# A change to a kernel

A Trainium2 kernel in raw Bass. Each change is traced through the code before it is run; then its result is given, and at the end why.

## The inputs

From the reference program:

~~~python
kernel_name = 'mk_vit_tower_cls_d2_tok_img4096_r4_eeacc0'
~~~

The reference program's inputs, by name, type and shape:

~~~text
x: float32 [32, 128, 64, 2]
cls_tok: float32 [1, 1, 1024]
L0_tok_log_dt: float32 [128, 2]
L0_tok_Lambda: float32 [64, 2]
L0_attn_Wqk_w: float32 [256, 1024]
L0_attn_Wqk_b: float32 [256]
L0_attn_Wv_w: float32 [128, 1024]
L0_attn_Wv_b: float32 [128]
L0_attn_Wo_w: float32 [1024, 128]
L0_attn_Wo_b: float32 [1024]
L0_ffn_W_org: float32 [1024, 1024]
L0_ffn_lora_down: float32 [8, 1024, 64]
L0_ffn_lora_up: float32 [8, 64, 1024]
L0_ffn_lora_keys: float32 [8, 128]
L0_ffn_Wq: float32 [128, 1024]
L1_attn_eta: float32 [1]
L1_ffn_gamma: float32 [1024]
L1_ffn_beta: float32 [1024]
L1_ffn_w1: float32 [1024, 1024]
L1_ffn_b1: float32 [1024]
L1_ffn_w3: float32 [1024, 1024]
L1_ffn_b3: float32 [1024]
~~~

## The kernel

This version passes the check below. Parts that the changes do not touch are left out, as marked.

~~~python
from contextlib import ExitStack
import math
import concourse.bass as bass
from concourse import mybir
F32 = mybir.dt.float32
BF16 = mybir.dt.bfloat16
I32 = mybir.dt.int32
F16 = mybir.dt.float16
ALU = mybir.AluOpType
ACT = mybir.ActivationFunctionType
X = mybir.AxisListType.X
P = 128
B, T, N, D = 32, 128, 64, 1024
KT = D // P
HEADS, HD = 8, 16
KEYS = T + 1
EXPERTS, RANK = 8, 64
RT = EXPERTS * RANK // P
LN_EPS = 1e-5
MAGIC = 12582912.0
QMAX = 127.0
CHUNKS, WIDTH = 4, 256
GROUP = 8
# ... lines 24 to 26 left out
X_SCALE, W_TOP, U_SCALE = 256.0, 32000.0, 2.0 ** -10
# ... lines 28 to 36 left out
        if name not in self.found:
            self.found[name] = self.nc.alloc_semaphore(f"{self.phase}_{name}")
        return self.found[name]
def after(eng, sem, count):
    if not isinstance(count, int) or count > 0:
        eng.wait_ge(sem, count)
def capped(count):
# ... lines 44 to 62 stand in the diff
        def sb(name, shape, dt=F32):
            return ctx.enter_context(nc.sbuf_tensor(name, shape, dt))
        def ps(name, shape):
            return ctx.enter_context(nc.psum_tensor(name, shape, F32))
        W = sb("tok_w", [P, T, B])
        Wswap = sb("tok_wswap", [P, T, B])
        A1 = sb("tok_a1", [P, T, CHUNKS])
# ... lines 70 to 74 left out
        with ExitStack() as sub:
            def tmp(name, shape, dt=F32):
                return sub.enter_context(nc.sbuf_tensor(name, shape, dt))
# ... lines 78 to 91 left out
            pt = [sub.enter_context(nc.psum_tensor(f"tok_pt{i}", [P, 4, T], F32)) for i in range(2)]
            sub_s = Sems(nc, sub, "toks")
            with nc.Block() as block:
# ... lines 95 to 115 left out
                def _(pe):
                    pe.wait_ge(sub_s["ident"], 2)
                    pe.wait_ge(sub_s["xn"], 64)
                    for j in range(16):
# ... lines 120 to 123 left out
                        src = (xn if j < 8 else xs)
# ... lines 125 to 153 left out
                    def go(ins):
                        count[0] += 1
                        ins.then_inc(sub_s["dve"], 1)
                        dve.wait_ge(sub_s["dve"], count[0])
# ... lines 158 to 246 left out
        stage = [sb(f"tok_st{i}", [P, GROUP, WIDTH]) for i in range(2)]
# ... lines 248 to 294 left out
                def exps(i, turn, odd):
                    act.wait_ge(s["arg"], i + 1)
                    act.activation(arg[odd][:], arg[odd][:], ACT.Exp).then_inc(s["exp"], 1)
# ... lines 298 to 317 left out
                def store(i, turn, odd):
                    sp.wait_ge(s["staged"], i + 1)
                    for a in range(CHUNKS):
                        sp.dma_start(x0_dram[:, bass.ds(i * GROUP, GROUP), a * WIDTH:(a + 1) * WIDTH],
                                     stage[odd][a * B:(a + 1) * B]).then_inc(s[f"stored{odd}"], 16)
# ... lines 323 to 325 left out
def transpose_tile(pe, out, src, ident, rows=P):
    for kt in range(KT):
        last = pe.transpose(out[:, kt, :rows], src[:, kt * P:(kt + 1) * P], ident[:rows, :rows])
    return last
def norm_stats(dve, s, tag, done, src, st, mv, ve, tick):
    rows = src.shape[0]
    dve.bn_stats(st[:rows, 0, :], src[:, 0:D // 2])
    dve.bn_stats(st[:rows, 1, :], src[:, D // 2:D]).then_inc(s[tag + "_bn"], 1)
    dve.wait_ge(s[tag + "_bn"], done + 1)
    finish_stats(dve, s, tag, done, st, mv, ve, tick, rows)
def finish_stats(dve, s, tag, done, st, mv, ve, tick, rows=P):
# ... lines 337 to 339 left out
    dve.tensor_scalar(ve[:rows, :], mv[:rows, 1:2], LN_EPS, None, ALU.add).then_inc(s[tag + "_ve"], 1)
class Chain:
    def __init__(self, eng, sem):
        self.eng, self.sem, self.count = eng, sem, 0
# ... lines 344 to 347 left out
def weight_phase(nc, w, ident, dram):
    with ExitStack() as ctx:
        s = Sems(nc, ctx, "wt")
        def sb(name, shape, dt=F32):
            return ctx.enter_context(nc.sbuf_tensor(name, shape, dt))
        flat = [sb(f"wt_flat{i}", [P, D]) for i in range(5)]
        small = sb("wt_keys", [EXPERTS, P])
# ... lines 355 to 357 left out
        sc = {m: sb(f"wt_sc{m}", [P, 1]) for m in ("w1", "w3")}
# ... lines 359 to 369 left out
        with nc.Block() as block:
            @block.sync
            def _(sp):
                def load(i, turn, odd):
                    after(sp, s["org_t"], i - 1)
                    after(sp, s["w3_q"], i - 1)
                    rows = bass.ds(i * P, P)
                    for m in ("org", "w1", "w3"):
                        sp.dma_start(raw[m, odd][:], dram[m][rows, :]).then_inc(s[f"raw{odd}"], 16)
# ... lines 379 to 476 left out
def attend_phase(nc, w, ident, carried, dram):
    with ExitStack() as ctx:
        def sb(name, shape, dt=F32):
            return ctx.enter_context(nc.sbuf_tensor("at_" + name, shape, dt))
        def ps(name, shape):
            return ctx.enter_context(nc.psum_tensor("at_" + name, shape, F32))
        SC = HD ** 0.5 * HEADS ** 0.5
        bo = sb("bo", [P, D])
        bv = sb("bv", [P, HEADS, HD])
        bqk = sb("bqk", [P, 2])
        mask = sb("mask", [P, HEADS])
        mhalf = sb("mhalf", [P, 1])
        qc = sb("qc", [P, 1])
        kc = sb("kc", [P, 1])
        vc = sb("vc", [P, HEADS, HD + 1])
        qcbd = sb("qcbd", [P, HEADS])
        kcbd = sb("kcbd", [P, HEADS])
        vall = sb("vall", [P, B, HD + 1, HEADS])
        sct = sb("sct", [P, B, HEADS])
        mean = sb("mean", [P, KT, B])
        st, mv, tick = sb("st", [P, 2, 6]), sb("mv", [P, 2]), sb("tick", [P, 1])
        ve, rstd = sb("ve", [P, 1]), sb("rstd", [P, 1])
        st1, mv1 = sb("st1", [P, 2, 6]), sb("mv1", [P, 2])
        ve1, rstd1 = sb("ve1", [P, 1]), sb("rstd1", [P, 1])
        ones = sb("ones", [P, 1])
# ... lines 502 to 511 stand in the diff
        qkv = ps("qkv", [P, 4, P])
        scores = ps("scores", [P, HEADS, P])
        small = ps("small", [P, 512])
        y = ps("y", [P, D])
# ... lines 516 to 521 stand in the diff
                    sp.dma_start(clsb[:], dram["cls"].rearrange("a b d -> (a b d)").partition_broadcast(P)).then_inc(s["cls"], 16)
                    sp.dma_start(bqk[:], dram["bqk"].rearrange("(h c) -> h c", c=2)).then_inc(s["in"], 16)
# ... lines 524 to 529 stand in the diff
                    pool.memset(mask[:], 1.0).then_inc(s["mask"], 1)
                    pool.wait_ge(s["mask"], 2)
                    pool.affine_select(out=mask[:], in_=mask[:], compare_op=ALU.is_ge, fill=0.0, base=0,
                                       pattern=[[-HD, HEADS]], channel_multiplier=1).then_inc(s["mask"], 1)
                    pool.wait_ge(s["mask"], 3)
                    pool.affine_select(out=mask[:], in_=mask[:], compare_op=ALU.is_ge, fill=0.0, base=HD - 1,
                                       pattern=[[HD, HEADS]], channel_multiplier=-1).then_inc(s["mask"], 1)
                    pool.wait_ge(s["ln_ve"], 1)
                    pool.tensor_tensor(rstd[:], ve[:], mhalf[:], ALU.pow).then_inc(s["rstd"], 1)
                @block.vector
                def _(dve):
# ... lines 541 to 550 left out
                    dve.tensor_scalar(xl[:], clsb[:], mv[:, 0:1], rstd[:], ALU.subtract, ALU.mult).then_inc(s["xl"], 1)
# ... lines 552 to 564 left out
                    dve.wait_ge(s["in"], 48)
                    dve.wait_ge(s["mask"], 4)
                    dve.wait_ge(s["ones"], 1)
                    dve.tensor_scalar(qc[:], qkv[:, 0, 0:1], bqk[:, 0:1], None, ALU.add)
                    dve.tensor_scalar(kc[:], qkv[:, 1, 0:1], bqk[:, 1:2], None, ALU.add)
                    dve.tensor_tensor(vc[:, :, 0:HD], qkv[:, 2, :].rearrange("p (h e) -> p h e", h=HEADS), bv[:],
                                      ALU.add).then_inc(s["c"], 1)
# ... lines 572 to 577 stand in the diff
                    pe.transpose(small[0:1, 0:P], wtop[:], ident[:]).then_inc(s["wrow"], 1)
                    pe.wait_ge(s["xl"], 1)
                    transpose_tile(pe, big, xl, ident).then_inc(s["t"], 1)
                    pe.wait_ge(s["wvec"], 1)
                    pe.matmul(small[:, 256:258], ones_row[:], wvec[:], start=True, stop=True).then_inc(s["wspread"], 1)
                    pe.wait_ge(s["xT"], 1)
                    for j, (name, swap) in enumerate((("wq", False), ("wk", False), ("wv", True))):
# ... lines 585 to 589 left out
                def _(act):
                    act.wait_ge(s["t"], 1)
                    act.activation(xT[:], big[:], ACT.Copy).then_inc(s["xT"], 1)
                    act.wait_ge(s["wscale"], 1)
                    act.activation(wpair[:, 0], w["wqkv"][:], ACT.Copy, scale=wscale[:, 0:1]).then_inc(s["whi"], 1)
        with ExitStack() as sub:
# ... lines 596 to 769 stand in the diff
                        dve.tensor_tensor(o2[:], small[:, 0:HEADS * (HD + 1)].rearrange("p (h e) -> p h e", h=HEADS),
                                          o1[:], ALU.add).then_inc(s["o2"], 1)
                        dve.wait_ge(s["o2"], b + 1)
                        dve.reciprocal(rs[:], o2[:, :, HD]).then_inc(s["rs"], 1)
# ... lines 774 to 832 stand in the diff
            s = Sems(nc, sub, "am")
            HB = T // HEADS
            z = sb2("z", [P, 2, KEYS])
            zs, zr = sb2("zs", [P, 2]), sb2("zr", [P, 2])
            ztop = sb2("ztop", [P, 2])
            ztmp = sb2("ztmp", [P, 2, KEYS])
            pc = sb2("pc", [P, 2, P])
# ... lines 840 to 847 left out
            x1c, t32 = (w["head"][:B, i, :] for i in range(2))
            xlc = sb2("xlc", [B, D])
            xlcT = sb2("xlcT", [P, KT, B])
            meanT = sb2("meanT", [P, KT, B])
            qr = sb2("qr", [P, B])
            sel = sb2("sel", [EXPERTS, RT, P])
# ... lines 854 to 860 stand in the diff
            top1, rtop = sb2("top1", [1, 3]), sb2("rtop", [1, 3])
            vec = sb2("vec", [1, 4])
            both, gdi, onesr = sb2("both", [1, 2]), sb2("gdi", [1, 1]), sb2("onesr", [1, P])
            with nc.Block() as block:
                @block.gpsimd
                def _(pool):
# ... lines 867 to 874 left out
                        pool.tensor_tensor(rstd[:B], ve[:B], mhalf[:B], ALU.pow).then_inc(s["rstd"], 1)
# ... lines 876 to 885 left out
                def _(pe):
# ... lines 887 to 910 left out
                    for half in range(2):
                        cols = slice(half * 512, half * 512 + 512)
# ... lines 913 to 926 left out
                    def base(half):
                        cols = slice(half * 512, half * 512 + 512)
# ... lines 929 to 946 left out
                    for half in range(2):
                        cols = slice(half * 512, half * 512 + 512)
# ... lines 949 to 961 left out
                @block.scalar
                def _(act):
                    act.wait_ge(s["zc"], 1)
                    for t in range(2):
                        last = act.activation(z[:, t, :], ztmp[:, t, :], ACT.Exp, accum_out=zs[:, t:t + 1])
                    last.then_inc(s["ze"], 1)
# ... lines 968 to 974 stand in the diff
                @block.vector
                def _(dve):
                    go = Chain(dve, s["dve"])
                    def largest(n):
                        first, end = FFN_PARTS[n]
                        dve.tensor_reduce(top[:, n:n + 1], w["raw"][:, first:end, :].rearrange("p s d -> p (s d)"),
# ... lines 981 to 999 left out
                    dve.tensor_copy(pcc[:].rearrange("p t r -> p (t r)"), y[0:1, 0:2 * P]).then_inc(s["pc"], 1)
# ... lines 1001 to 1035 left out
                    dve.tensor_copy(tick[:], ones[:]).then_inc(s["top"], 1)
# ... lines 1037 to 1062 left out
                    dve.tensor_copy(carried["scale"][:], scores[:, 4, 0:4])
def split_phase(nc, w, ident, carried, xc_dram):
    with ExitStack() as ctx:
        s = Sems(nc, ctx, "sp")
        def sb(name, shape, dt=F32):
            return ctx.enter_context(nc.sbuf_tensor("sp_" + name, shape, dt))
        scale = carried["scale"]
# ... lines 1070 to 1097 left out
def last_phase(nc, w, ident, carried, dram):
    with ExitStack() as ctx:
        def sb(name, shape, dt=F32):
            return ctx.enter_context(nc.sbuf_tensor("tw_" + name, shape, dt))
        def ps(name, shape, dt=F32):
            return ctx.enter_context(nc.psum_tensor("tw_" + name, shape, dt))
        rows = {n: sb("row_" + n, [P, D]) for n in ("gamma", "beta", "b1", "b3")}
        eta = sb("eta", [P, 1])
        mhalf = sb("mhalf", [P, 1])
        x1 = [sb(f"x1_{i}", [P, D]) for i in range(2)]
# ... lines 1108 to 1111 left out
        xT = [w["spare"][:, 0, :].bitcast(F16).rearrange("p (s k) -> p s k", k=P), sb("xT", [P, 2 * KT, P], F16)[:]]
# ... lines 1113 to 1118 left out
        qT, q2T = sb("qT", [P, KT, P], BF16), sb("q2T", [P, KT, P], BF16)
        st, mv, tick = sb("st", [P, 2, 6]), sb("mv", [P, 2]), sb("tick", [P, 1])
        st3, mv3 = sb("st3", [P, 2, 6]), sb("mv3", [P, 2])
        (ve, rstd, rp1, nbm, v3, s3, am, sx, inv, am2, sx2, inv2, low, rsum, rinv, es, gc) = (
            sb(n, [P, 1]) for n in ("ve", "rstd", "rp1", "nbm", "v3", "s3", "am", "sx", "inv", "am2", "sx2",
                                    "inv2", "low", "rsum", "rinv", "es", "gc"))
# ... lines 1125 to 1139 left out
        pt, turns = gram[:, 0:P], ubank[:].rearrange("p a b -> p (a b)")
# ... lines 1141 to 1168 left out
                    def load(b, turn, odd):
                        after(sp, s["x2_1"], b - 1)
                        sp.dma_start(x1[odd][:], dram["x1"][b]).then_inc(s[f"x1_{odd}"], 16)
# ... lines 1172 to 1192 left out
                    def store(b, turn, odd):
                        sp.wait_ge(s["o"], b + 1)
                        sp.dma_start(dram["out"][b, 1:, :] if isinstance(b, int) else
                                     dram["out"][bass.ds(b, 1), 1:, :].rearrange("a t d -> (a t) d"),
                                     ob[:]).then_inc(s["stored"], 16)
# ... lines 1198 to 1214 left out
                        def stage(b, turn, odd):
                            after(pe, s[f"x2_{half}"], b)
                            cols = slice(half * 512, half * 512 + 512)
                            for kt in range(first, end):
                                hi, lo = (w["pair"][:, kt, k, cols] for k in range(2))
                                pe.matmul(y[:, cols], xT[odd][:, kt, :], hi, start=(kt == 0), stop=False)
                                pe.matmul(y[:, cols], xT[odd][:, kt, :], lo, start=False, stop=False)
                                pe.matmul(y[:, cols], xT[odd][:, KT + kt, :], hi, start=False, stop=False)
# ... lines 1223 to 1242 left out
                    def turn_p(b, turn, odd):
                        pe.wait_ge(s["prob"], b + 1)
                        pe.wait_ge(s["pc3"], b + 1)
                        pe.wait_ge(s["um"], capped(b + 2))
                        pe.transpose(pt, prob[:, 0:P], ident[:]).then_inc(s["pt"], 1)
                        pe.transpose(turns[0:3, 0:P], pc3[:], ident[:])
                        pe.transpose(turns[0:1, P:2 * P], gc[:], ident[:]).then_inc(s["rowt"], 1)
# ... lines 1250 to 1297 left out
                    def high(b, turn, odd):
                        act.wait_ge(s["xm"], b + 1)
                        after(act, s["readt"], b)
                        after(act, s["xmT"], 16 * b)
                        act.activation(xmh, xm[:], ACT.Copy).then_inc(s["xmh"], 1)
# ... lines 1303 to 1310 left out
                    def exps(b, turn, odd):
                        act.activation(warm[:, 1:2], warm[:, 2:3], ACT.Exp)
                        act.wait_ge(s["low"], b + 1)
                        after(act, s["es"], b)
                        act.activation(prob[:], gram[:, 0:KEYS], ACT.Exp, bias=low[:], scale=-X_SCALE ** -2,
                                       accum_out=rsum[:])\
                           .then_inc(s["prob"], 1)
# ... lines 1318 to 1321 left out
                    def p_out(b, turn, odd):
                        act.wait_ge(s["pt"], b + 1)
                        act.activation(pTh[:], pt, ACT.Copy, scale=P_SCALE).then_inc(s["pTh"], 1)
# ... lines 1325 to 1345 left out
                        pool.tensor_tensor(rstd[:], ve[:], mhalf[:], ALU.pow).then_inc(s["rstd"], 1)
# ... lines 1347 to 1453 left out
                            dve.scalar_tensor_tensor(x2[:, cols], y[:, cols], carried["scale"][:, 3:4], x1[odd][:, cols],
                                                     ALU.mult, ALU.add).then_inc(s[f"x2_{half}"], 1)
# ... lines 1456 to 1556 left out
def tower_program(nc, x, cls_tok, log_dt, lam, wqk, bqk, wv, bv, wo, bo, worg, down, up, keys, wq, eta,
# ... lines 1558 to 1562 left out
    with ExitStack() as ctx:
        def sb(name, shape, dt=F32):
            return ctx.enter_context(nc.sbuf_tensor(name, shape, dt))
        ident = sb("ident", [P, P])
# ... lines 1567 to 1611 left out
~~~

## The check

Each version is built for the chip and then run in the instruction-level simulator with its race detector on. The run must end, and the outputs must be finite and agree with the reference within bounds. A version can fail by a data race, a semaphore race, a deadlock, NaN or inf, wrong values, a read of memory that it has not written, or a refusal by the build. The simulator fills memory that was never written with NaN and refuses most reads of bytes that still belong to an earlier tile.

## Change 1, to the kernel above

~~~diff
--- before.py
+++ after.py
@@ -44,19 +44,19 @@
     return min(count, B) if isinstance(count, int) else count
 def spread(ap, axis, shape):
     return ap.unsqueeze(axis).to_broadcast(shape)
-def pipeline(eng, stages, head, tail, total=B):
+def pipeline(eng, stages, head, tail, total=B, unroll=2):
     offsets = [offset for _, offset in stages]
-    def step(turn, odd, static):
+    def step(turn, k, static):
         for stage, offset in stages:
-            if not static or 0 <= 2 * turn + odd + offset < total:
-                stage(2 * turn + odd + offset, turn + (odd + offset) // 2, (odd + offset) % 2)
+            if not static or 0 <= unroll * turn + k + offset < total:
+                stage(unroll * turn + k + offset, turn + (k + offset) // unroll, (k + offset) % unroll)
     for i in range(-max(offsets), head):
-        step(i // 2, i % 2, True)
-    with eng.Fori(head // 2, tail // 2) as turn:
-        step(turn, 0, False)
-        step(turn, 1, False)
+        step(i // unroll, i % unroll, True)
+    with eng.Fori(head // unroll, tail // unroll) as turn:
+        for k in range(unroll):
+            step(turn, k, False)
     for i in range(tail, total - min(offsets)):
-        step(i // 2, i % 2, True)
+        step(i // unroll, i % unroll, True)
 def token_phase(nc, x, log_dt, lam_in, x0_dram, ident):
     with ExitStack() as ctx:
         s = Sems(nc, ctx, "tok")
@@ -502,10 +502,11 @@
         xl = sb("xl", [P, D])
         xT = sb("xT", [P, KT, P])
         pair16 = xT[:].rearrange("p a b -> p (a b)").bitcast(F16).rearrange("p (k a b) -> p k a b", k=2, a=KT)
-        xTh, xTl = pair16[:, 0], pair16[:, 1]
+        eo, kus, kb = sb("eo", [P, 2]), sb("kus", [P, 2]), sb("kb", [P, 2])
+        bo3, ones3 = sb("bo3", [3, D], BF16), sb("ones3", [3, P], BF16)
         wpair = sb("wpair", [P, 2, 3, KT, P], F16)
         unscale = sb("unscale", [P, 1])
-        mone, nb1 = sb("mone", [P, 1]), sb("nb1", [P, 1])
+        mone = sb("mone", [P, 1])
         wtop, wm, wvec = sb("wtop", [P, 1]), sb("wm", [1, 1]), sb("wvec", [1, 2])
         ones_row, wscale = sb("ones_row", [1, P]), sb("wscale", [P, 2])
         big = ps("big", [P, KT, P])
@@ -516,6 +517,8 @@
         with ExitStack() as sub:
             s = Sems(nc, sub, "ac")
             clsb = sub.enter_context(nc.sbuf_tensor("at_clsb", [P, D], F32))
+            piece = sub.enter_context(nc.sbuf_tensor("at_piece", [1, 3, D], BF16))
+            rest = sub.enter_context(nc.sbuf_tensor("at_rest", [1, D], F32))
             with nc.Block() as block:
                 @block.sync
                 def _(sp):
@@ -524,6 +527,10 @@
                     sp.dma_start(bv[:].rearrange("p h e -> p (h e)"), dram["bv"].partition_broadcast(P)).then_inc(s["in"], 16)
                     sp.dma_start(bo[:], dram["bo"].partition_broadcast(P)).then_inc(s["in"], 16)
                     sp.wait_ge(s["in"], 48)
+                    sp.wait_ge(s["pieces"], 1)
+                    for k in range(3):
+                        sp.dma_start(bo3[k:k + 1, :], piece[:, k, :]).then_inc(s["bo3"], 16)
+                    sp.wait_ge(s["bo3"], 48)
                 @block.gpsimd
                 def _(pool):
                     pool.memset(mhalf[:], -0.5).then_inc(s["mask"], 1)
@@ -572,6 +579,15 @@
                     dve.wait_ge(s["c"], 1)
                     dve.tensor_scalar(qcbd[:], mask[:], qc[:], None, ALU.mult)
                     dve.tensor_scalar(kcbd[:], mask[:], kc[:], None, ALU.mult)
+                    dve.memset(ones3[:], 1.0)
+                    go(dve.tensor_reduce(eo[:], mask[:].rearrange("p (a b) -> p b a", b=2), X, ALU.add))
+                    dve.tensor_scalar(kus[:], eo[:], unscale[:], None, ALU.mult)
+                    dve.tensor_scalar(kb[:], eo[:], bqk[:, 1:2], None, ALU.mult)
+                    go(dve.tensor_copy(piece[:, 0, :], bo[0:1, :]))
+                    go(dve.tensor_tensor(rest[:], bo[0:1, :], piece[:, 0, :], ALU.subtract))
+                    go(dve.tensor_copy(piece[:, 1, :], rest[:]))
+                    go(dve.tensor_tensor(rest[:], rest[:], piece[:, 1, :], ALU.subtract))
+                    dve.tensor_copy(piece[:, 2, :], rest[:]).then_inc(s["pieces"], 1)
                 @block.tensor
                 def _(pe):
                     pe.wait_ge(s["wtop"], 1)
@@ -596,174 +612,213 @@
             def sb2(name, shape, dt=F32):
                 return sub.enter_context(nc.sbuf_tensor("at_" + name, shape, dt))
             s = Sems(nc, sub, "at")
-            x0, xb = ([w["down"][:, 4 * n + 2 * i:4 * n + 2 * i + 2, :].rearrange("p a b -> p (a b)") for i in range(2)]
-                      for n in range(2))
+            RING = 4
+            x0 = [w["down"][:, 2 * k:2 * k + 2, :].rearrange("p a b -> p (a b)") for k in range(RING)]
             x1 = [w["up"][:, i, :] for i in range(2)]
             xl1 = w["up"][:, 2, :]
-            kbd = w["up"][:, 3, :].rearrange("p (h k) -> p h k", h=HEADS)
+            xp = w["up"][:, 3, :].bitcast(F16)
+            xh, xlow = xp[:, 0:D], xp[:, D:2 * D]
+            xTh, xTl = pair16[:, 0], pair16[:, 1]
             p = [sb2(f"p_{i}", [P, HEADS, KEYS]) for i in range(2)]
-            qT, kT = sb2("qT", [P, P]), sb2("kT", [P, P])
-            top, top2 = sb2("top", [P, HEADS]), sb2("top2", [P, HEADS])
+            qT = sb2("qT", [P, P])
+            kEO = sb2("kEO", [P, 2, P])
+            top, top2, ntop = sb2("top", [P, HEADS]), sb2("top2", [P, HEADS]), sb2("ntop", [P, HEADS])
             pT = sb2("pT", [P, HEADS, P])
             o1, o2 = sb2("o1", [P, HEADS, HD + 1]), sb2("o2", [P, HEADS, HD + 1])
             rs, rstd8 = sb2("rs", [P, HEADS]), sb2("rstd8", [P, 1])
             rstd18 = sb2("rstd18", [P, 1])
             xl1h, xl1l = ([w["head"][:, i, :].bitcast(F16)[:, k * D:(k + 1) * D] for i in range(2)] for k in range(2))
             ones16 = sb2("ones16", [P, 1], F16)
-            nb0, xscale = sb2("nb0", [P, 1]), sb2("xscale", [P, 1])
+            nb0, nb1 = sb2("nb0", [P, 1]), sb2("nb1", [P, 1])
             ao, aoT = sb2("ao", [P, P]), sb2("aoT", [P, P])
+            def stats(dve, tag, done, src, st, mv, ve):
+                dve.bn_stats(st[:, 0, :], src[:, 0:D // 2])
+                dve.bn_stats(st[:, 1, :], src[:, D // 2:D]).then_inc(s[tag + "_bn"], 1)
+                dve.wait_ge(s[tag + "_bn"], done + 1)
+                dve.memset(tick[:], 0.0)
+                dve.bn_aggr(mv[:], st[:]).then_inc(s[tag + "_mv"], 1)
+                dve.wait_ge(s[tag + "_mv"], done + 1)
+                dve.tensor_scalar(ve[:], mv[:, 1:2], LN_EPS, X_SCALE ** -2, ALU.add, ALU.mult).then_inc(s[tag + "_ve"], 1)
             with nc.Block() as block:
                 @block.sync
                 def _(sp):
-                    def load(b, turn, odd):
-                        after(sp, s["xl"], b - 1)
-                        after(sp, s["xb"], b - 1)
-                        sp.dma_start(x0[odd][:], dram["x0"][b]).then_inc(s[f"x0_{odd}"], 16)
-                    def store(b, turn, odd):
+                    def load(b, turn, k):
+                        after(sp, s["x1"], b - 3)
+                        sp.dma_start(x0[k][:], dram["x0"][b]).then_inc(s[f"x0_{k}"], 16)
+                    def turn_h(b, turn, k):
+                        sp.wait_ge(s["ones16"], 1)
+                        sp.wait_ge(s["xh"], b + 1)
+                        sp.wait_ge(s["xT_free"], b + 1)
+                        sp.dma_start_transpose(xTh, xh).then_inc(s["xTh"], 16)
+                    def turn_l(b, turn, k):
+                        sp.wait_ge(s["ones16"], 1)
+                        sp.wait_ge(s["xlow"], b + 1)
+                        sp.dma_start_transpose(xTl, xlow).then_inc(s["xTl"], 16)
+                    def store(b, turn, k):
                         sp.wait_ge(s["x1"], b + 1)
-                        sp.dma_start(dram["x1"][b], x1[odd][:]).then_inc(s[f"stored{odd}"], 16)
-                    def store_pair(b, turn, odd):
+                        sp.dma_start(dram["x1"][b], x1[k % 2][:]).then_inc(s[f"stored{k % 2}"], 16)
+                    def store_pair(b, turn, k):
                         sp.wait_ge(s["xl1l"], b + 1)
-                        sp.dma_start(dram["xp"][b], w["head"][:, odd, :].bitcast(F16)).then_inc(s[f"paired{odd}"], 16)
-                    pipeline(sp, [(load, 2), (store_pair, -3), (store, -2)], 6, 28)
+                        sp.dma_start(dram["xp"][b], w["head"][:, k % 2, :].bitcast(F16)).then_inc(s[f"paired{k % 2}"], 16)
+                    pipeline(sp, [(store, -2), (load, 2), (turn_h, 1), (turn_l, 1), (store_pair, -2)], 8, 28, unroll=RING)
                     for odd in range(2):
                         sp.wait_ge(s[f"stored{odd}"], 16 * (B // 2))
                         sp.wait_ge(s[f"paired{odd}"], 16 * (B // 2))
                 @block.tensor
                 def _(pe):
-                    def turn_x(b, turn, odd):
-                        pe.wait_ge(s["xl"], b + 1)
-                        after(pe, s["pT"], b - 1)
-                        transpose_tile(pe, big, xl, ident).then_inc(s["t"], 1)
-                    def values(b, turn, odd):
+                    def project(b, turn, k):
+                        pe.wait_ge(s["xTh"], 16 * (b + 1))
+                        pe.wait_ge(s["xTl"], 16 * (b + 1))
+                        after(pe, s["kv"], b)
+                        after(pe, s["mean"], b - 3)
+                        for j, swap in enumerate((False, False, True)):
+                            for kt in range(KT):
+                                wh, wl = wpair[:, 0, j, kt, :], wpair[:, 1, j, kt, :]
+                                xhi, xlo = xTh[:, kt, :], xTl[:, kt, :]
+                                products = ((xhi, wh), (xhi, wl), (xlo, wh)) if swap else ((wh, xhi), (wh, xlo), (wl, xhi))
+                                for n, (l, r) in enumerate(products):
+                                    last = pe.matmul(qkv[:, j, :], l, r, start=(kt == 0 and n == 0),
+                                                     stop=(kt == KT - 1 and n == 2))
+                        last.then_inc(s["qkv"], 1)
+                    def turn_p(b, turn, k):
+                        pe.wait_ge(s["p"], b + 1)
+                        after(pe, s["pT"], b)
+                        for h in range(HEADS):
+                            last = pe.transpose(big[:, h, :], p[k % 2][:, h, 0:P], ident[:])
+                        last.then_inc(s["pt"], 1)
+                    def pairs(b, part):
+                        for parity in range(2):
+                            for g in (part, part + 2):
+                                rows = slice(32 * g, 32 * g + 32)
+                                last = pe.matmul(scores[:, 2 * g + parity, :], qT[rows, :], kEO[rows, parity, :],
+                                                 start=True, stop=True)
+                        last.then_inc(s[f"s{part}"], 1)
+                    def score0(b, turn, k):
+                        pe.wait_ge(s["kv"], b + 1)
+                        after(pe, s["p"], b)
+                        pairs(b, 0)
+                        pe.matmul(small[:, 256:256 + HEADS], qT[:], kcbd[:], start=True, stop=True)
+                        for parity in range(2):
+                            last = pe.matmul(small[:, 264:264 + HEADS], kEO[:, parity, :], qcbd[:], start=(parity == 0),
+                                             stop=(parity == 1))
+                        last.then_inc(s["sc"], 1)
+                    def score1(b, turn, k):
+                        pe.wait_ge(s["s0"], b + 1)
+                        pairs(b, 1)
+                    def values(b, turn, k):
                         pe.wait_ge(s["pT"], b + 1)
                         for h in range(HEADS):
                             last = pe.matmul(small[:, h * (HD + 1):(h + 1) * (HD + 1)], pT[:, h, :],
                                              vall[:, bass.ds(b, 1), :, h].rearrange("p a e -> p (a e)"),
                                              start=True, stop=True)
                         last.then_inc(s["pv"], 1)
-                    def project(b, turn, odd):
-                        pe.wait_ge(s["xT"], b + 1)
-                        after(pe, s["kv"], b)
-                        after(pe, s["mean"], b - 3)
-                        for j, swap in enumerate((False, False, True)):
-                            for kt in range(KT):
-                                wh, wl = wpair[:, 0, j, kt, :], wpair[:, 1, j, kt, :]
-                                xh, xlow = xTh[:, kt, :], xTl[:, kt, :]
-                                products = ((xh, wh), (xh, wl), (xlow, wh)) if swap else ((wh, xh), (wh, xlow), (wl, xh))
-                                for n, (l, r) in enumerate(products):
-                                    last = pe.matmul(qkv[:, j, :], l, r, start=(kt == 0 and n == 0),
-                                                     stop=(kt == KT - 1 and n == 2))
-                        last.then_inc(s["qkv"], 1)
-                    def turn_o(b, turn, odd):
-                        pe.wait_ge(s["ao"], b + 1)
-                        after(pe, s["mean"], b - 2)
-                        pe.transpose(qkv[:, 3, :], ao[:], ident[:]).then_inc(s["aot"], 1)
-                    def mean_x(b, turn, odd):
+                    def mean_x(b, turn, k):
                         pe.wait_ge(s["xl1l"], b + 1)
-                        after(pe, s["mean"], b)
-                        pe.wait_ge(s["aoT"], capped(b + 3))
+                        pe.wait_ge(s["kv"], capped(b + 4))
                         for kt in range(KT):
                             cols = slice(kt * P, (kt + 1) * P)
-                            pe.matmul(qkv[:, 3, kt:kt + 1], xl1h[odd][:, cols], ones16[:], start=True, stop=False)
-                            last = pe.matmul(qkv[:, 3, kt:kt + 1], xl1l[odd][:, cols], ones16[:], start=False, stop=True)
+                            pe.matmul(qkv[:, 3, kt:kt + 1], xl1h[k % 2][:, cols], ones16[:], start=True, stop=False)
+                            last = pe.matmul(qkv[:, 3, kt:kt + 1], xl1l[k % 2][:, cols], ones16[:], start=False, stop=True)
                         last.then_inc(s["meant"], 1)
-                    def score(b, turn, odd):
-                        after(pe, s["sm1"], b)
-                        for half in range(2):
-                            pe.wait_ge(s[f"kbd{half}"], b + 1)
-                            heads = slice(half * 4, half * 4 + 4)
-                            pe.matmul(scores[:, heads, :], qT[:], kbd[:, heads, :], start=True, stop=True)\
-                              .then_inc(s[f"s{half}"], 1)
-                        after(pe, s["o2"], b)
-                        pe.matmul(small[:, 256:256 + HEADS], qT[:], kcbd[:], start=True, stop=True)
-                        last = pe.matmul(small[:, 264:264 + HEADS], kT[:], qcbd[:], start=True, stop=True)
-                        last.then_inc(s["sc"], 1)
-                    def out_project(b, turn, odd):
+                    def turn_o(b, turn, k):
+                        pe.wait_ge(s["ao"], b + 1)
+                        after(pe, s["x1"], b)
+                        pe.transpose(y[:, 0:P], ao[:], ident[:]).then_inc(s["aot"], 1)
+                    def out_project(b, turn, k):
                         pe.wait_ge(s["aoT"], b + 1)
-                        after(pe, s["x1"], b)
                         for half in range(2):
                             cols = slice(half * 512, half * 512 + 512)
-                            last = pe.matmul(y[:, cols], aoT[:], w["wo"][:, cols], start=True, stop=True)
+                            pe.matmul(y[:, cols], aoT[:], w["wo"][:, cols], start=True, stop=False)
+                            last = pe.matmul(y[:, cols], ones3[:], bo3[:, cols], start=False, stop=True)
                         last.then_inc(s["y"], 1)
-                    def turn_p(b, turn, odd):
-                        pe.wait_ge(s["xT"], capped(b + 2))
-                        for h in range(HEADS):
-                            if h % 4 == 0:
-                                pe.wait_ge(s[f"p{h // 4}"], b + 1)
-                            last = pe.transpose(big[:, h, :], p[odd][:, h, 0:P], ident[:])
-                        last.then_inc(s["pt"], 1)
                     pe.wait_ge(s["ones16"], 1)
-                    pipeline(pe, [(project, 0), (values, -1), (score, 0), (turn_o, -1), (turn_x, 1), (mean_x, -3),
-                                  (out_project, -1), (turn_p, 0)], 6, 28)
+                    pipeline(pe, [(project, 0), (turn_p, -1), (mean_x, -3), (score0, 0), (values, -1), (score1, 0), (turn_o, -1),
+                                  (out_project, -1)], 8, 28, unroll=RING)
                 @block.scalar
                 def _(act):
-                    def x_out(b, turn, odd):
-                        act.wait_ge(s["t"], b + 1)
-                        act.activation(xTh, big[:], ACT.Copy).then_inc(s["xTh"], 1)
-                    def norm_x(b, turn, odd):
+                    def norm_x(b, turn, k):
                         act.wait_ge(s["nb0"], b + 1)
-                        after(act, s["t"], b)
-                        act.activation(xl[:], x0[odd][:], ACT.Identity, bias=nb0[:], scale=rstd8[:]).then_inc(s["xl"], 1)
-                    def norm_1(b, turn, odd):
+                        after(act, s["xlow"], b)
+                        act.activation(xl[:], x0[k][:], ACT.Identity, bias=nb0[:], scale=rstd8[:]).then_inc(s["xl"], 1)
+                    def high(b, turn, k):
+                        act.wait_ge(s["xl"], b + 1)
+                        after(act, s["xTh"], 16 * b)
+                        act.activation(xh, xl[:], ACT.Copy).then_inc(s["xh"], 1)
+                    def p_out(b, turn, k):
+                        act.wait_ge(s["pt"], b + 1)
+                        after(act, s["pv"], b)
+                        act.activation(pT[:], big[:], ACT.Copy).then_inc(s["pT"], 1)
+                    def norm_1(b, turn, k):
                         act.wait_ge(s["nb1"], b + 1)
                         after(act, s["xl1l"], b)
-                        act.activation(xl1[:], x1[odd][:], ACT.Identity, bias=nb1[:], scale=rstd18[:]).then_inc(s["xl1"], 1)
-                    def high_1(b, turn, odd):
+                        act.activation(xl1[:], x1[k % 2][:], ACT.Identity, bias=nb1[:], scale=rstd18[:]).then_inc(s["xl1"], 1)
+                    def high_1(b, turn, k):
                         act.wait_ge(s["xl1"], b + 1)
                         after(act, s["meant"], b - 1)
-                        after(act, s[f"paired{odd}"], 16 * turn)
-                        act.activation(xl1h[odd], xl1[:], ACT.Copy).then_inc(s["xl1h"], 1)
-                    def o_out(b, turn, odd):
+                        after(act, s[f"paired{k % 2}"], 32 * turn + 16 * (k // 2))
+                        act.activation(xl1h[k % 2], xl1[:], ACT.Copy).then_inc(s["xl1h"], 1)
+                    def o_out(b, turn, k):
                         act.wait_ge(s["aot"], b + 1)
-                        act.activation(aoT[:], qkv[:, 3, :], ACT.Copy).then_inc(s["aoT"], 1)
-                    def exps(b, turn, odd):
-                        for half in range(2):
-                            act.wait_ge(s[f"sm{half}"], b + 1)
-                            heads = slice(half * 4, half * 4 + 4)
-                            act.activation(p[odd][:, heads, :], p[odd][:, heads, :], ACT.Exp).then_inc(s[f"p{half}"], 1)
-                    def p_out(b, turn, odd):
-                        act.wait_ge(s["pt"], b + 1)
-                        act.activation(pT[:], big[:], ACT.Copy).then_inc(s["pT"], 1)
-                    pipeline(act, [(norm_x, 1), (norm_1, -2), (high_1, -2), (o_out, -1), (x_out, 1), (exps, 0), (p_out, 0)], 6, 28)
+                        act.activation(aoT[:], y[:, 0:P], ACT.Copy).then_inc(s["aoT"], 1)
+                    def exps(b, turn, k):
+                        act.wait_ge(s["ntop"], b + 1)
+                        act.activation(p[k % 2][:, :, T], p[k % 2][:, :, T], ACT.Exp).then_inc(s["pc"], 1)
+                        for h in range(HEADS):
+                            last = act.activation(p[k % 2][:, h, 0:P], scores[:, h, :], ACT.Exp, bias=ntop[:, h:h + 1])
+                        last.then_inc(s["p"], 1)
+                    pipeline(act, [(norm_x, 1), (high, 1), (p_out, -1), (norm_1, -2), (high_1, -2), (o_out, -1), (exps, 0)],
+                             8, 28, unroll=RING)
                 @block.gpsimd
                 def _(pool):
-                    def pow0(b, turn, odd):
+                    def pow1(b, turn, k):
+                        pool.wait_ge(s["l1_ve"], b + 1)
+                        after(pool, s["xl1"], b)
+                        pool.tensor_tensor(rstd18[:], ve1[:], mhalf[:], ALU.pow).then_inc(s["rstd18"], 1)
+                        pool.wait_ge(s["rstd18"], b + 1)
+                        pool.tensor_tensor(nb1[:], mv1[:, 0:1], rstd18[:], ALU.mult).then_inc(s["nb1p"], 1)
+                        pool.wait_ge(s["nb1p"], b + 1)
+                        pool.tensor_tensor(nb1[:], nb1[:], mone[:], ALU.mult).then_inc(s["nb1"], 1)
+                    def low_1(b, turn, k):
+                        pool.wait_ge(s["xl1h"], b + 1)
+                        pool.tensor_tensor(xl1l[k % 2], xl1, xl1h[k % 2], ALU.subtract).then_inc(s["xl1l"], 1)
+                    def pow0(b, turn, k):
                         pool.wait_ge(s["ln_ve"], b + 1)
                         after(pool, s["xl"], b)
-                        pool.tensor_tensor(rstd[:], ve[:], mhalf[:], ALU.pow).then_inc(s["rstd"], 1)
-                        pool.wait_ge(s["rstd"], b + 1)
-                        pool.tensor_tensor(rstd8[:], rstd[:], xscale[:], ALU.mult).then_inc(s["rstd8"], 1)
+                        pool.tensor_tensor(rstd8[:], ve[:], mhalf[:], ALU.pow).then_inc(s["rstd8"], 1)
                         pool.wait_ge(s["rstd8"], b + 1)
                         pool.tensor_tensor(nb0[:], mv[:, 0:1], rstd8[:], ALU.mult).then_inc(s["nb0p"], 1)
                         pool.wait_ge(s["nb0p"], b + 1)
                         pool.tensor_tensor(nb0[:], nb0[:], mone[:], ALU.mult).then_inc(s["nb0"], 1)
-                    def pow1(b, turn, odd):
-                        pool.wait_ge(s["l1_ve"], b + 1)
-                        after(pool, s["xl1"], b)
-                        pool.tensor_tensor(rstd1[:], ve1[:], mhalf[:], ALU.pow).then_inc(s["rstd1"], 1)
-                        pool.wait_ge(s["rstd1"], b + 1)
-                        pool.tensor_tensor(rstd18[:], rstd1[:], xscale[:], ALU.mult).then_inc(s["rstd18"], 1)
-                        pool.wait_ge(s["rstd18"], b + 1)
-                        pool.tensor_tensor(nb1[:], mv1[:, 0:1], rstd18[:], ALU.mult).then_inc(s["nb1p"], 1)
-                        pool.wait_ge(s["nb1p"], b + 1)
-                        pool.tensor_tensor(nb1[:], nb1[:], mone[:], ALU.mult).then_inc(s["nb1"], 1)
-                    def low_1(b, turn, odd):
-                        pool.wait_ge(s["xl1h"], b + 1)
-                        pool.tensor_tensor(xl1l[odd], xl1, xl1h[odd], ALU.subtract).then_inc(s["xl1l"], 1)
-                    def bias(b, turn, odd):
-                        pool.wait_ge(s[f"x0_{odd}"], 16 * (turn + 1))
-                        after(pool, s["x1"], b - 1)
-                        pool.tensor_tensor(xb[odd][:], x0[odd][:], bo[:], ALU.add).then_inc(s["xb"], 1)
-                    pool.memset(xscale[:], X_SCALE).then_inc(s["xscale"], 1)
-                    pool.wait_ge(s["xscale"], 1)
-                    pipeline(pool, [(pow0, 1), (pow1, -2), (bias, 0), (low_1, -2)], 6, 28)
+                    pipeline(pool, [(pow1, -2), (low_1, -2), (pow0, 2)], 8, 28, unroll=RING)
                 @block.vector
                 def _(dve):
                     dve.memset(ones16[:], 1.0).then_inc(s["ones16"], 1)
-                    def norm_o(b, turn, odd):
-                        dve.wait_ge(s["p1"], b + 1)
-                        dve.tensor_tensor(o1[:], spread(p[odd][:, :, T], 2, [P, HEADS, HD + 1]), vc[:],
+                    dve.memset(tick[:], 0.0).then_inc(s["xT_free"], 1)
+                    def residual(b, turn, k):
+                        dve.wait_ge(s["y"], b + 1)
+                        after(dve, s[f"stored{k % 2}"], 32 * turn + 16 * (k // 2))
+                        dve.tensor_tensor(x1[k % 2][:], y[:], x0[k][:], ALU.add).then_inc(s["x1"], 1)
+                        dve.wait_ge(s["x1"], b + 1)
+                        after(dve, s["nb1"], b)
+                        stats(dve, "l1", b, x1[k % 2], st1, mv1, ve1)
+                    def keys(b, turn, k):
+                        dve.wait_ge(s["qkv"], b + 1)
+                        after(dve, s["s1"], b)
+                        dve.tensor_scalar(qT[:], qkv[:, 0, :], unscale[:], bqk[:, 0:1], ALU.mult, ALU.add)\
+                           .then_inc(s["xT_free"], 1)
+                        for parity in range(2):
+                            dve.tensor_scalar(kEO[:, parity, :], qkv[:, 1, :], kus[:, parity:parity + 1],
+                                              kb[:, parity:parity + 1], ALU.mult, ALU.add)
+                        dve.scalar_tensor_tensor(vall[:, bass.ds(b, 1), 0:HD, :].rearrange("p a e h -> p h (a e)"),
+                                                 qkv[:, 2, :].rearrange("p (h e) -> p h e", h=HEADS), unscale[:], bv[:],
+                                                 ALU.mult, ALU.add).then_inc(s["kv"], 1)
+                    def x_low(b, turn, k):
+                        dve.wait_ge(s["xh"], b + 1)
+                        after(dve, s["xTl"], 16 * b)
+                        dve.tensor_tensor(xlow, xl[:], xh, ALU.subtract).then_inc(s["xlow"], 1)
+                    def norm_o(b, turn, k):
+                        dve.wait_ge(s["pc"], b + 1)
+                        dve.tensor_tensor(o1[:], spread(p[k % 2][:, :, T], 2, [P, HEADS, HD + 1]), vc[:],
                                           ALU.mult).then_inc(s["o1"], 1)
                         dve.wait_ge(s["pv"], b + 1)
                         dve.wait_ge(s["o1"], b + 1)
@@ -774,59 +829,29 @@
                         dve.wait_ge(s["rs"], b + 1)
                         dve.scalar_tensor_tensor(ao[:].rearrange("p (h e) -> p h e", h=HEADS), o2[:, :, 0:HD], 1.0 / SC,
                                                  spread(rs[:], 2, [P, HEADS, HD]), ALU.mult, ALU.mult).then_inc(s["ao"], 1)
-                    def keys(b, turn, odd):
-                        dve.wait_ge(s["qkv"], b + 1)
-                        dve.tensor_scalar(kT[:], qkv[:, 1, :], unscale[:], bqk[:, 1:2], ALU.mult, ALU.add).then_inc(s["kT"], 1)
-                        dve.tensor_scalar(qT[:], qkv[:, 0, :], unscale[:], bqk[:, 0:1], ALU.mult, ALU.add)
-                        dve.wait_ge(s["kT"], b + 1)
-                        full = [P, HEADS // 2, P]
-                        for half in range(2):
-                            heads = slice(half * 4, half * 4 + 4)
-                            dve.tensor_tensor(kbd[:, heads, :], spread(kT[:], 1, full), spread(mask[:, heads], 2, full),
-                                              ALU.mult).then_inc(s[f"kbd{half}"], 1)
-                        dve.scalar_tensor_tensor(vall[:, bass.ds(b, 1), 0:HD, :].rearrange("p a e h -> p h (a e)"),
-                                                 qkv[:, 2, :].rearrange("p (h e) -> p h e", h=HEADS), unscale[:], bv[:],
-                                                 ALU.mult, ALU.add).then_inc(s["kv"], 1)
-                    def mean_out(b, turn, odd):
+                    def softmax(b, turn, k):
+                        dve.wait_ge(s["s1"], b + 1)
+                        dve.tensor_reduce(top[:, 0:4], scores[:, 0:4, :], X, ALU.max)
+                        dve.tensor_reduce(top[:, 4:8], scores[:, 4:8, :], X, ALU.max).then_inc(s["top"], 1)
+                        dve.wait_ge(s["sc"], b + 1)
+                        dve.tensor_scalar(sct[:, bass.ds(b, 1), :].rearrange("p a h -> p (a h)"),
+                                          small[:, 264:264 + HEADS], 1.0, None, ALU.mult)
+                        dve.wait_ge(s["top"], b + 1)
+                        dve.tensor_tensor(top2[:], small[:, 256:256 + HEADS], top[:], ALU.max).then_inc(s["top2"], 1)
+                        dve.wait_ge(s["top2"], b + 1)
+                        after(dve, s["p"], b)
+                        dve.tensor_tensor(p[k % 2][:, :, T], small[:, 256:256 + HEADS], top2[:], ALU.subtract).then_inc(s["spc"], 1)
+                        dve.tensor_scalar(ntop[:], top2[:], -1.0, None, ALU.mult).then_inc(s["ntop"], 1)
+                    def norm_a(b, turn, k):
+                        dve.wait_ge(s[f"x0_{k}"], 16 * (turn + 1))
+                        after(dve, s["nb0"], b)
+                        stats(dve, "ln", b, x0[k], st, mv, ve)
+                    def mean_out(b, turn, k):
                         dve.wait_ge(s["meant"], b + 1)
                         dve.tensor_scalar(mean[:, :, bass.ds(b, 1)], qkv[:, 3, 0:KT].unsqueeze(2), 1.0 / X_SCALE, None, ALU.mult)\
                            .then_inc(s["mean"], 1)
-                    def softmax(b, turn, odd):
-                        for half in range(2):
-                            dve.wait_ge(s[f"s{half}"], b + 1)
-                            heads = slice(half * 4, half * 4 + 4)
-                            last = dve.tensor_reduce(top[:, heads], scores[:, heads, :], X, ALU.max)
-                        last.then_inc(s["top"], 1)
-                        dve.wait_ge(s["top"], b + 1)
-                        dve.wait_ge(s["sc"], b + 1)
-                        dve.tensor_tensor(top2[:], small[:, 256:256 + HEADS], top[:], ALU.max).then_inc(s["top2"], 1)
-                        dve.tensor_scalar(sct[:, bass.ds(b, 1), :].rearrange("p a h -> p (a h)"),
-                                          small[:, 264:264 + HEADS], 1.0, None, ALU.mult)
-                        dve.wait_ge(s["top2"], b + 1)
-                        after(dve, s["pt"], b - 1)
-                        dve.tensor_tensor(p[odd][:, :, T], small[:, 256:256 + HEADS], top2[:], ALU.subtract)
-                        for half in range(2):
-                            heads = slice(half * 4, half * 4 + 4)
-                            dve.tensor_tensor(p[odd][:, heads, 0:P], scores[:, heads, :],
-                                              spread(top2[:, heads], 2, [P, HEADS // 2, P]), ALU.subtract)\
-                               .then_inc(s[f"sm{half}"], 1)
-                    def norm_a(b, turn, odd):
-                        dve.wait_ge(s[f"x0_{odd}"], 16 * (turn + 1))
-                        after(dve, s["nb0"], b)
-                        norm_stats(dve, s, "ln", b, x0[odd][:], st, mv, ve, tick)
-                    def residual(b, turn, odd):
-                        dve.wait_ge(s["y"], b + 1)
-                        dve.wait_ge(s["xb"], b + 1)
-                        after(dve, s[f"stored{odd}"], 16 * turn)
-                        dve.tensor_tensor(x1[odd][:], y[:], xb[odd][:], ALU.add).then_inc(s["x1"], 1)
-                        dve.wait_ge(s["x1"], b + 1)
-                        after(dve, s["nb1"], b)
-                        norm_stats(dve, s, "l1", b, x1[odd][:], st1, mv1, ve1, tick)
-                    def x_low(b, turn, odd):
-                        dve.wait_ge(s["xTh"], b + 1)
-                        dve.tensor_tensor(xTl, big[:], xTh, ALU.subtract).then_inc(s["xT"], 1)
-                    pipeline(dve, [(norm_a, 1), (residual, -2), (keys, 0), (norm_o, -1),
-                                   (softmax, 0), (x_low, 1), (mean_out, -3)], 6, 28)
+                    pipeline(dve, [(residual, -2), (keys, 0), (x_low, 1), (norm_o, -1), (softmax, 0), (norm_a, 2),
+                                   (mean_out, -3)], 8, 28, unroll=RING)
         with ExitStack() as sub:
             def sb2(name, shape, dt=F32):
                 return sub.enter_context(nc.sbuf_tensor("am_" + name, shape, dt))
@@ -854,7 +879,7 @@
             sr, er, nr = sb2("sr", [B, EXPERTS]), sb2("er", [B, EXPERTS]), sb2("nr", [B, 1])
             esum, einv = sb2("esum", [B, 1]), sb2("einv", [B, 1])
             cT = sb2("cT", [EXPERTS, B])
-            uc, ucrow = sb2("uc", [P, RT, B]), sb2("ucrow", [B, RT, P])
+            uc, ucrow = sb2("uc", [P, RT, B]), xl[:B, 0:RT * P].rearrange("b (j p) -> b j p", j=RT)
             mean2, g32 = sb2("m2", [B, 1]), sb2("g32", [B, 1])
             m8 = small
             top = sb2("top", [P, 3])
@@ -968,7 +993,7 @@
                     act.wait_ge(s["xlct"], 1)
                     act.activation(xlcT[:], big[:, :, 0:B], ACT.Copy).then_inc(s["xlcT"], 1)
                     act.wait_ge(s["ucr"], 1)
-                    act.activation(ucrow[:], scores[:B, 0:RT, :], ACT.Copy).then_inc(s["ucrow"], 1)
+                    act.activation(ucrow, scores[:B, 0:RT, :], ACT.Copy).then_inc(s["ucrow"], 1)
                     act.wait_ge(s["nr"], 1)
                     act.activation(er[:], sr[:], ACT.Exp, bias=nr[:], scale=128.0 ** -0.5, accum_out=esum[:])\
                        .then_inc(s["ee"], 1)
~~~

### Trace

1. Hunks in order.
 - `pipeline`: gains `unroll`, default 2.
 - Constants: `xTh/xTl` move; `eo, kus, kb, bo3, ones3` added; `nb1` moved into the inner scope.
 - "ac" block: `piece`, `rest`; semaphores `pieces`, `bo3`; three SBUF DMAs.
 - "at" block: `x0` becomes a ring of 4; `xb`, `kbd`, `kT`, `xscale` go; DMA transposes fill `xTh/xTl`; scores use row tiles; `turn_o` moves to `y`; the bias enters by a K=3 matmul; stage order and offsets change; `mean_x` has new waits.
 - "am" block: `ucrow` becomes a view of `xl`.

2. `pipeline` with unroll 4, head 8, tail 28: the first step is i=-2, giving turn -1, k 2, index -4+2=-2. The loop runs turns 2..6, so i=8..27, and `load` there reaches at most 29. The static tail runs i=28..34, since the least offset is -3. The default still yields the old numbering for other callers.

3. "ac": `eo[p,b]` sums mask heads of parity b; `go(...)` precedes `kus` and `kb`. The definition of `go` in this function, and the writer of `unscale`, lie in left-out lines. `piece` is split in chained steps; `sp.wait_ge(s["pieces"], 1)` precedes the DMAs and `bo3` is awaited at its full 48. `bo` arrived with `in` 48. No operand here is unwritten on the printed lines.

4. Does the x0 ring overwrite a live slot? `load(b)` waits x1 >= b-3, meaning residual(b-4) is finished; at b=4 that is x1 >= 1. Norm_x of the old item feeds that residual through xl, xh, the transpose and qkv. Slot counts `16 * (turn + 1)` hold with one DMA per four items. For x1, `32 * turn + 16 * (k // 2)` equals 16*(b//2), the earlier stores of that parity; b=6 gives 48. Both counts agree.

5. Transposes: `turn_h(b)` waits xT_free >= b+1. The memset gives 1 and keys(b-1) gives b+1, after project(b-1). `turn_l` follows on SP. `high(b)` waits xTh >= 16b, `x_low(b)` waits xTl >= 16b, and norm_x(b) waits xlow >= b. The Trainium skill's DMA page warns that two streams that transpose corrupt each other; both transposes here are issued from SP, which is one stream. The operands are 2-byte SBUF tiles.

6. Row tiles: `pairs` part 0 uses g=0 into heads 0,1 (first scores bank) and g=2 into heads 4,5 (second bank). Part 1 uses g=1 and g=3 into those same banks. Writes from different row tiles of one tiling mode into one bank and quadrant must not overlap; `pe.wait_ge(s["s0"], b + 1)` in score1 separates the parts. The next score0 waits p >= b, after DVE and ACT have read the scores. kEO zeroes the other parity, so each 32-row product is one head. The K=3 bias product shares row group 0 with the full matmul before it and adds to the same group with `start=False`.

7. Bank `small`: score0(b) waits kv >= b+1 and p >= b, so norm_o(b-2) and softmax(b-1) have read. Softmax(b) waits s1, which PE raises after values(b-1). Bank `y`: turn_o(b) waits x1 >= b; out_project waits aoT. Bank pair `big`: turn_p(b) waits pT >= b. These reads and writes are ordered.

8. Deadlock question, middle trip i=12. PE project(12) needs turns issued in trip 11. DVE keys(12) needs project(12). norm_o(11) needs values(11), which follows score0(12), which needs keys(12), earlier on DVE. p_out(11) precedes norm_1 on ACT. turn_o(11) needs residual(10), first on DVE. norm_x(13) needs pow0(13) from trip 11. Pool low_1(10) needs high_1(10), issued before o_out(11) on ACT. No wait points backward.

9. `mean_x` against `mean_out` in `qkv[:, 3, ...]`. The old stage had `after(pe, s["mean"], b)`; it is removed. What now orders mean_out(b-1) on DVE, which reads columns 0:KT, before mean_x(b) on PE overwrites them? In trip i, mean_x(i-3) follows project(i), which carries `after(pe, s["mean"], b - 3)`. For i=12: mean >= 9, so mean_out(8) is done before mean_x(9). For i=31: mean >= 28, so mean_out(27) precedes mean_x(28). The steady state closes there.

10. Tail trip i=32: project(32) does not exist, since the static test drops index 32. mean_x(29) is still issued, and needs mean_out(28), the last DVE stage of trip 31. Its own waits are xl1l >= 30 and kv >= capped(33)=32.
 - kv 32 comes from keys(31), before mean_out(28) on DVE.
 - xl1l 30 leads through xl1h, xl1, nb1 and l1_ve to residual(29), first on DVE in trip 31, also before.
 - turn_p(31), just ahead on PE, waits p >= 32, which leads to exps(31) and ntop from softmax(31), again before mean_out(28); its pT >= 31 is older.
 - high_1(29) waits meant >= 28, PE's own earlier increment.
 Nothing carries mean_out(28)'s completion to PE.

11. Trip 33: mean_x(30) waits xl1l >= 31, leading to residual(30), first on DVE in trip 32; mean_out(29) ends that trip. turn_o(31) in trip 32 adds ao >= 32 (norm_o(31)) and x1 >= 31, both ahead of mean_out(29). Trip 34: mean_x(31) reaches back only to residual(31) in trip 33, and mean_out(30) follows it. So three pairs are unordered, in the same columns of one PSUM bank. A PE write beside a VectorE read there is what the skill's PSUM page calls a collision, with no arbitration by the hardware.

12. Remaining places. `ucrow` on `xl[:B, 0:512]` fits D=1024 and is used after the "at" block. p's T column: softmax(b) waits p >= b, and norm_o(b-2) was earlier on DVE. Exp into p[k%2] follows p_out(b-1), whose pt covers turn_p(b-2). The aoT overwrite waits aot, after out_project(b-1) on PE. Each closes on its wait.

13. Weighing: values, indices and progress hold on the printed lines. The missing order is structural for items 29, 30 and 31 on every schedule, though DVE would often finish the short read in time, so wrong values are less likely than a report from the race detector. The forecast is a data race on `qkv[:, 3, 0:KT]` between mean_out and the next mean_x in the drain of the pipeline.

Verdict before the run: it fails with a data race (chance of passing: 22 in 100).

### Result

The version failed with a data race.

~~~text
PsumBankConflict: PSUM bank conflict (core 0): PE WRITE(at_qkv) and the earlier DVE READ(at_qkv) both use PSUM bank 2, partitions 0-31, and nothing orders them: the earlier instruction is DVE instruction #1358 and engine PE is only synchronized with DVE instructions through #1357.
Prior Instruction I-6023 : DVE TensorScalarPtr wait:S[at_meant]>=29 out=[dt.float32@at_mean_set+28:[[256, 128], [32, 8]]] in=[dt.float32@at_qkv_set+384:[[512, 128], [1, 8]], 0.00390625] op0=AluOpType.mult reverse0=False op1=AluOpType.bypass reverse1=False apply_transpose=False is_tensor_scalar_addr=False is_scalar_tensor_tensor=False is_tensor_tensor_scan=False negate_second_output=False  update:S[at_mean]++1
Current Instruction I-4286 :  PE Matmult wait:S[at_kv]>=32 out=[dt.float32@at_qkv_set+384:[[512, 128], [1, 1]]] in=[dt.float16@at_ones16_set:[[1, 128], [1, 1]], dt.float16@w_ffn_set+2048:[[36864, 128], [1, 128]]] start_tensor_calc=True stop_tensor_calc=False tile_size=(128, 128) tile_position=(0, 0) 
  Fil
~~~

## Trying a fix

Step 10 of the trace found it: the DVE read with `S[at_meant]>=29` writing mean column 28 is mean_out(28), #1358, and the PE write waiting `S[at_kv]>=32` is mean_x(29). Steps 9 and 11 locate the removed `mean` wait and the other pairs.

~~~diff
--- before.py
+++ after.py
@@ -715,4 +715,5 @@
                     def mean_x(b, turn, k):
                         pe.wait_ge(s["xl1l"], b + 1)
+                        after(pe, s["mean"], b)
                         pe.wait_ge(s["kv"], capped(b + 4))
                         for kt in range(KT):
~~~

mean_x(29), (30) and (31) now wait for mean_out(28), (29) and (30). In earlier trips project(b + 3) already made the same wait, so the count brings no new cycle; each awaited read ends the preceding DVE trip and needs only an earlier mean_x. No space is added. The remaining risk is a fault after the first report, chiefly the "am" use of ucrow on xl, whose surrounding lines are partly left out, or wrong values. Chance of passing: 84 in 100.

The patched version passed the check.

The pass confirms that this order was what the check lacked; nothing was run on a chip. The patch cures the fault and gives up the overlap of `mean_x(29)` to `mean_x(31)` with the preceding `mean_out`. The forecast's "needs only an earlier mean_x" is too narrow: `mean_out(28)` also stands behind `softmax(31)` on DVE, though the PE work that this needs is issued in trip 31. The `ucrow` risk rested partly on left-out lines.

## Why change 1 failed

The rule is that two engines' uses of one PSUM bank and quadrant need an order; it comes from the message. Before the change, `after(pe, s["mean"], b)` in `mean_x` itself gave that order, in the loop and in the drain alike.

The Trainium skill's PSUM page says that a TensorE write colliding with a VectorE read raises an error and returns wrong data, so on a chip the mean could come out wrong if the two overlap; this was not run.

The trace in hindsight. The forecast of the trace was right. Step 10 decided it, and it holds: it names the pair and the wait that the message reports.

Step 3 leaves `go` and the writer of `unscale` to left-out lines; the verdict does not need them. Step 11's pairs for items 30 and 31 follow from the same missing wait but are not in the message; the patched version's wait, mean >= 30 and mean >= 31, orders both. Its pass shows that the ring, transposes, row tiles and waits of steps 4 to 8 meet this check; it settles nothing about the chip.

To carry over. When a stage's own wait is dropped because an earlier stage on that engine already waits for the same semaphore, run the pipeline's drain by hand: the earlier stage stops at the last item while the stage with the later offset still issues.
